# A change to a kernel

A Trainium2 kernel in raw Bass. Each change is traced through the code before it is run; then its result is given, and at the end why.

## The inputs

From the reference program:

~~~python
kernel_name = 'mk_gnn_preln_d2_gnn_r8_4a36c8'
~~~

The reference program's inputs, by name, type and shape:

~~~text
x: float32 [6250, 128]
src: int32 [100000]
dst: int32 [100000]
edge_type_16: int32 [100000]
L0_gnn_basis1: float32 [8, 128, 128]
L0_gnn_w_comp1: float32 [16, 8]
L0_gnn_loop_w1: float32 [128, 128]
L0_gnn_bias1: float32 [128]
L0_gnn_basis2: float32 [8, 128, 128]
L0_gnn_w_comp2: float32 [16, 8]
L0_gnn_loop_w2: float32 [128, 128]
L0_gnn_bias2: float32 [128]
L1_gnn_W1: float32 [128, 128]
L1_gnn_a1_src: float32 [4, 32]
L1_gnn_a1_dst: float32 [4, 32]
L1_gnn_b1: float32 [128]
L1_gnn_g1: float32 [128]
L1_gnn_beta1: float32 [128]
L1_gnn_W2: float32 [128, 128]
L1_gnn_a2_src: float32 [4, 32]
L1_gnn_a2_dst: float32 [4, 32]
L1_gnn_b2: float32 [128]
L1_gnn_g2: float32 [128]
L1_gnn_beta2: float32 [128]
~~~

## The kernel

This version passes the check below. Parts that the changes do not touch are left out, as marked.

~~~python
import concourse.bass as bass
from concourse import mybir
from contextlib import ExitStack
N = 6250
E = 100000
D = 128
NR = 16
NBAS = 8
P = 128
NW = 49
NPAD = NW * P
LASTROWS = N - (NW - 1) * P
RF = 112
TPR = 7
RL = TPR * P
NT = RF * TPR
NS = 832
CH = 32
NC = NS // CH
CW = 136
GR = 96
SR = 64
TG = 64
SRR = 16
NROW = NPAD + P
FIRST = 96
EVERY = 9
NK = (NS - 1 - FIRST) // EVERY + 1
TAIL = 2
NKP = 96
NSG = 16
BIG = 1.0e30
EPS = 1e-5
class Tok:
    def __init__(self, eng, fn, after):
        self.eng, self.fn, self.after = eng, fn, after
        self.sem = None
        self.load = False
        self.value = None
        self.needed = False
class Queue:
    def __init__(self):
        self.ops = {k: [] for k in "vatgs"}
        self.dma_count = {}
        self.chained = "vag"
    def do(self, eng, fn, *after, alone=False):
        t = Tok(eng, fn, [a for a in after if a is not None])
        if eng in self.chained and not alone:
            t.after += [x for x in self.ops[eng][-1:] if x.sem is None and not x.load]
        self.ops[eng].append(t)
        for a in t.after:
            a.needed = True
        return t
    def dma(self, eng, fn, sem, *after):
        t = self.do(eng, fn, *after, alone=True)
        t.sem = sem
        self.dma_count[sem] = self.dma_count.get(sem, 0) + 16
        t.value = self.dma_count[sem]
        return t
    def number(self):
        for ops in self.ops.values():
            n = 0
            for t in ops:
                if t.sem is None and t.needed:
                    n += 1
                    t.value = n
    def emit(self, eng, e, sems, dsems):
        seen = {}
        for t in self.ops[eng]:
            for a in t.after:
                sem = dsems[a.sem] if a.sem is not None else sems[a.eng]
                key = a.sem if a.sem is not None else a.eng
                if seen.get(key, 0) < a.value:
                    e.wait_ge(sem, a.value)
# ... lines 75 to 78 left out
            elif t.needed:
                ins.then_inc(sems[eng], 1)
def build(nc, I, out, dbg=None):
    f32 = mybir.dt.float32
    i32 = mybir.dt.int32
    ALU = mybir.AluOpType
    ACT = mybir.ActivationFunctionType
    q = Queue()
    ctx = ExitStack()
    with ctx:
        def sb(name, shape, dt=f32):
            return ctx.enter_context(nc.sbuf_tensor(name, shape, dt))
        Tt = [nc.dram_tensor(f"Ttab{l}", [NR * NROW, D], f32).ap() for l in range(2)]
        T2 = [nc.dram_tensor(f"Gtab{l}", [NPAD, 132], f32).ap() for l in range(2)]
        X1D = nc.dram_tensor("X1D", [NPAD, D], f32).ap()
        AC = sb("AC", [P, 51 * CW])
        XW = sb("XW", [P, 50 * CW])
        Gr = sb("Gr", [P, GR * CW])
        Sr = sb("Sr", [P, SR * P])
        SRC = sb("SRC", [P, NS], i32)
        GID = sb("GID", [P, NS], i32)
        DL = sb("DL", [P, NS])
        DST = sb("DST", [P, NS])
        IL = sb("IL", [P, NS])
        OFF = sb("OFF", [1, NS], i32)
        OFT = sb("OFT", [1, NS], i32)
        OF3 = sb("OF3", [1, NS], i32)
        flag = sb("flag", [1, 1], i32)
        CONT = sb("CONT", [1, NS + 1])
        PFR = sb("PFR", [1, NS])
        PBR = sb("PBR", [1, NS])
# ... lines 110 to 113 left out
        hn = sb("hn", [P, 2, P])
        hT = sb("hT", [P, 2, P])
        lw = [sb(f"lw{l}", [P, P]) for l in range(2)]
        rb = [sb(f"rb{l}", [P, P]) for l in range(2)]
# ... lines 118 to 131 left out
        nb = sb("nb", [P, NW])
        bf16 = mybir.dt.bfloat16
        identb = sb("identb", [P, P], bf16)
        A3 = sb("A3", [P, 50 * 12], bf16)
# ... lines 136 to 139 left out
        LL = sb("LL", [1, 132])
        FF = sb("FF", [1, 132])
        PF = sb("PF", [1, 132])
        PB = sb("PB", [1, 132])
        ST = sb("ST", [1, 132])
        SB = sb("SB", [1, 132])
        left = sb("left", [1, 1], i32)
        CC = sb("CC", [1, 2, P])
# ... lines 148 to 151 left out
        B = [ctx.enter_context(nc.psum_tensor(f"B{i}", [P, 512], f32)) for i in range(8)]
        esem = {k: ctx.enter_context(nc.semaphore(f"done_{k}")) for k in "vatgs"}
        dsem = {}
        def dma_sem(name):
            dsem[name] = ctx.enter_context(nc.semaphore(name))
            return name
# ... lines 158 to 172 left out
        FL = RL
        hold = sb("hold", [P, 4 * RL + 48])
        sbf = hold[:, 0:512].bitcast(bf16).rearrange("p (i e) -> p i e", i=2)
        sts = hold[:, 512:1024].bitcast(bf16).rearrange("p (i e) -> p i e", i=2)
        FB, MM, zz, dc = (hold[:, 1024 + 256 * k:1280 + 256 * k].rearrange("p (i e) -> p i e", i=2) for k in range(4))
        dx = hold[:, 2048:2304]
        penF, penL, ads = (hold[:, 2304 + 128 * k:2432 + 128 * k] for k in range(3))
        rl = Gr[:, NPAD:NPAD + 2048].rearrange("p (i j e) -> p i j e", i=2, j=2)
        fin = Gr[:, NPAD + 2048:NPAD + 2048 + 6 * NW * 4].rearrange("p (k e) -> p k e", k=3)
# ... lines 182 to 189 left out
        spb = [XW[0:RF, 6144 + k * 64:6144 + k * 64 + 64] for k in range(0)] + [
            hold[0:RF, k * (RL // 2):(k + 1) * (RL // 2)].bitcast(bf16) for k in range(6)]
        spi = hold[0:RF, 3 * RL:4 * RL].bitcast(i32)
        wbi = hold[0:RF, 4 * RL:4 * RL + 7].bitcast(i32)
        wbf = hold[0:RF, 4 * RL + 7:4 * RL + 14]
        wb2 = hold[0:RF, 4 * RL + 14:4 * RL + 28].bitcast(bf16)
        slb = hold[0:RF, 4 * RL + 28:4 * RL + 32].bitcast(bf16)
        sli = hold[0:RF, 4 * RL + 32:4 * RL + 39].bitcast(i32)
        i_src, i_dst, i_rel = I["src"], I["dst"], I["edge_type_16"]
        m_f = [q.do("v", lambda e, t=t, v=v: e.memset(t, v)) for t, v in ((fsi, 0), (fdi, N), (fri, 0), (fni, N))]
        s_flat = dma_sem("flat")
        ld_flat = None
        REST = E - (RF - 1) * RL
        for t, src, o, m in ((fsi, i_src, 0, m_f[0]), (fdi, i_dst, 0, m_f[1]), (fri, i_rel, 0, m_f[2]), (fni, i_dst, 1, m_f[3])):
            r = REST - o
            q.dma("s", lambda e, t=t, src=src, o=o: e.dma_start(
                t[0:RF - 1, :], src[o:o + (RF - 1) * RL].rearrange("(p j) -> p j", j=RL)), s_flat, m)
            ld_flat = q.dma("s", lambda e, t=t, src=src, o=o, r=r: e.dma_start(
                t[RF - 1:RF, 0:r], src[o + (RF - 1) * RL:E].rearrange("(p j) -> p j", p=1)), s_flat, m)
        s_par = dma_sem("params")
        s_x = dma_sem("x")
# ... lines 211 to 214 left out
        par = {}
        def load(eng, name, dst, src):
            par[name] = q.dma(eng, lambda e: e.dma_start(dst, src), dma_sem(f"p_{name}"))
        def row(ap):
            return ap.partition_broadcast(P)
        def col(ap):
            return ap.rearrange("(p a) -> p a", a=1)
# ... lines 222 to 235 left out
        Wd = [nc.dram_tensor(f"Wrel{l}", [NR, P, P], f32).ap() for l in range(2)]
# ... lines 237 to 241 left out
        def mix():
            mb = q.do("v", lambda e: e.tensor_reduce(out=mkb, in_=ident[:, :].rearrange("p (b h) -> p b h", b=NBAS),
                                                     axis=mybir.AxisListType.X, op=ALU.add), c_ident)
            mh = q.do("v", lambda e: e.tensor_reduce(out=mkh, in_=ident[:, :].rearrange("p (b h) -> p h b", b=NBAS),
                                                     axis=mybir.AxisListType.X, op=ALU.add))
            w3 = hn[:, 0, :].rearrange("p (r b) -> p r b", b=NBAS)
            free = {}
            put = []
            for l in range(2):
                t = q.do("v", lambda e, l=l: e.tensor_tensor(
                    w3, wc[:, l, :].rearrange("p (r b) -> p r b", b=NBAS), mkb.unsqueeze(1).to_broadcast([P, NR, NBAS]), ALU.mult),
                    mh, par[f"wc{l + 1}"])
                t = q.do("v", lambda e, l=l: e.tensor_reduce(out=wcb[l], in_=w3, axis=mybir.AxisListType.X, op=ALU.add), t)
                t = q.do("v", lambda e, l=l: e.tensor_tensor(
                    wdg[l].rearrange("p (r h) -> p r h", h=16), wcb[l].unsqueeze(2).to_broadcast([P, NR, 16]),
                    mkh.unsqueeze(1).to_broadcast([P, NR, 16]), ALU.mult), t)
                for k in range(4):
                    half, c, bk = k // 2, k % 2, (0, 2, 3, 4)[k]
                    stage = Sr[:, l * 2048 + half * 1024 + c * 512:l * 2048 + half * 1024 + c * 512 + 512]
                    mm = q.do("t", lambda e, l=l, half=half, c=c, bk=bk: e.matmul(
                        B[bk][:, :], wdg[l][:, half * P:(half + 1) * P], bas[l][:, c * 512:(c + 1) * 512], start=True, stop=True),
                        t, par[f"bas{l + 1}"], free.get(bk))
                    ev = q.do("a", lambda e, stage=stage, bk=bk: e.copy(stage, B[bk][:, :]), mm, alone=True)
                    free[bk] = ev
                    if c == 1:
                        put.append(q.dma("a", lambda e, l=l, half=half: e.dma_start(
                            Wd[l][half * 8:half * 8 + 8].rearrange("r (h k) o -> (r h) (k o)", h=16),
                            Sr[:, l * 2048 + half * 1024:l * 2048 + (half + 1) * 1024]), s_wd, ev, free[(0, 2, 3, 4)[k - 1]]))
            for l in range(2):
                t_wall[l] = q.dma("a", lambda e, l=l: e.dma_start(wall[l], Wd[l].rearrange("r i o -> i r o")), s_wl, put[-1])
            t_wall[0] = t_wall[1]
        t_wall = [None, None]
        def layer_stats(src, *after):
            ts = [q.do("v", lambda e, w=w: e.bn_stats(st6[:, w, :], src(w)), *after, alone=True) for w in range(NW)]
            for w in range(NW):
                t = q.do("v", lambda e, w=w: e.bn_aggr(mv[:, w, :], st6[:, w, :]), ts[w], alone=True)
            t = q.do("v", lambda e: e.tensor_scalar(out=rstd[:, :], in0=mv[:, :, 1], scalar1=EPS, scalar2=None, op0=ALU.add), t)
            t = q.do("a", lambda e: e.sqrt(rstd[:, :], rstd[:, :]), t)
            t = q.do("v", lambda e: e.reciprocal(rstd[:, :], rstd[:, :]), t)
            return q.do("v", lambda e: e.scalar_tensor_tensor(out=nb[:, :], in0=mv[:, :, 0], scalar=-1.0, in1=rstd[:, :], op0=ALU.mult, op1=ALU.mult), t)
        mix()
        t_stats = layer_stats(lambda w: acw[:, w, 0:D], ld_x)
        c_ios = q.do("g", lambda e: e.iota(iosS, pattern=[[1, NS]], base=0, channel_multiplier=0,
                                           allow_small_or_imprecise_dtypes=True))
        c_tri = q.do("g", lambda e: e.affine_select(
            out=tri, in_=ones[0:RF, 0:RF], compare_op=ALU.is_gt, fill=0.0, base=0,
            pattern=[[1, RF]], channel_multiplier=-1), c_ones)
        c_sli = q.do("g", lambda e: e.iota(sli, pattern=[[1, TPR]], base=0, channel_multiplier=TPR))
        def flat3(x):
            return x.rearrange("p (b e) -> p b e", b=TPR)
        t_dF = q.do("v", lambda e: e.tensor_copy(dF, fdi), ld_flat)
        t_tF = q.do("v", lambda e: e.tensor_copy(tF, fni))
        t = q.do("v", lambda e: e.tensor_tensor(lF, dF, tF, ALU.is_gt), t_tF)
        t = q.do("v", lambda e: e.tensor_reduce(out=small[:, 0:1], in_=lF, axis=mybir.AxisListType.X, op=ALU.add), t)
        t = q.do("t", lambda e: e.matmul(B[1][0:1, 0:1], small[:, 0:1], ones[0:RF, 0:1], start=True, stop=True), t, c_ones)
        t_flag = q.do("v", lambda e: e.tensor_copy(flag[0:1, 0:1], B[1][0:1, 0:1]), t)
        f_db, f_k, f_rk = (Gr[0:RF, 9904 + k * RL:9904 + (k + 1) * RL] for k in range(3))
        f_lt = Gr[0:RF, 9904 + 3 * RL:9904 + 3 * RL + RF]
        f_eq = Gr[0:RF, 9904 + 3 * RL + RF:9904 + 3 * RL + 2 * RF]
        f_t, f_j, f_x = sF, gF, lF
        f_cmp = Sr[0:RF, 0:8 * RL].bitcast(mybir.dt.bfloat16).rearrange("p (j e) -> p j e", j=16)
        f_part = hold[0:RF, 0:16]
        f_one = hold[0:RF, 16:20].bitcast(i32)
        s_const, s_ready, s_row, s_rank, s_sc, s_back = (
            ctx.enter_context(nc.semaphore(f"sort_{n}")) for n in ("const", "ready", "row", "rank", "scatter", "back"))
        SRT = [nc.dram_tensor(f"sorted{k}", [RF * RL + 1, 1], i32).ap() for k in range(3)]
        def rank(e):
            flagged = e.alloc_register("unsorted")
            e.reg_load(flagged, flag[0:1, 0:1])
            with e.If_ne(flagged, 0):
                e.memset(f_rk, 0.0)
                e.tensor_scalar(out=f_x, in0=dF, scalar1=1024.0, scalar2=None, op0=ALU.mult)
                e.memset(f_db.bitcast(i32), N)
                e.drain()
                e.wait_ge(s_const, 1)
                def one_row(r):
                    e.sem_inc(s_ready, 1)
                    e.wait_ge(s_row, 16)
                    e.sem_clear(s_row)
                    e.tensor_copy(f_k, f_db.bitcast(i32))
                    e.drain()
                    e.scalar_tensor_tensor(out=f_k, in0=f_k, scalar=1024.0, in1=f_j, op0=ALU.mult, op1=ALU.add)
                    e.scalar_tensor_tensor(out=f_t, in0=f_j, scalar=f_eq[:, bass.ds(r, 1)], in1=f_x, op0=ALU.mult, op1=ALU.add)
                    e.drain()
                    e.tensor_scalar(out=f_t, in0=f_t, scalar1=f_lt[:, bass.ds(r, 1)], scalar2=None, op0=ALU.add)
                    e.drain()
                    for g in range(RL // 16):
                        e.tensor_tensor(f_cmp, f_k.unsqueeze(1).to_broadcast([RF, 16, RL]),
                                        f_t[:, 16 * g:16 * g + 16].unsqueeze(2).to_broadcast([RF, 16, RL]), ALU.is_lt)
                        e.drain()
                        e.tensor_reduce(out=f_part, in_=f_cmp, axis=mybir.AxisListType.X, op=ALU.add)
                        e.drain()
                        e.tensor_tensor(f_rk[:, 16 * g:16 * g + 16], f_rk[:, 16 * g:16 * g + 16], f_part, ALU.add)
                        e.drain()
                with e.Fori(0, RF - 1) as r:
                    one_row(r)
                e.memset(f_db.bitcast(i32), N)
                e.drain()
                one_row(RF - 1)
                e.tensor_copy(f_k.bitcast(i32), f_rk)
                e.drain()
                e.sem_inc(s_rank, 1)
            return e.nop()
        def rows(e):
            flagged = e.alloc_register("unsorted")
            e.reg_load(flagged, flag[0:1, 0:1])
            with e.If_ne(flagged, 0):
                with e.Fori(0, RF - 1) as r:
                    e.wait_ge(s_ready, 1)
                    e.sem_clear(s_ready)
                    e.dma_start(f_db.bitcast(i32), i_dst[bass.ds(r * RL, RL)].partition_broadcast(RF)).then_inc(s_row, 16)
                e.wait_ge(s_ready, 1)
                e.sem_clear(s_ready)
                e.dma_start(f_db[:, 0:REST].bitcast(i32), i_dst[(RF - 1) * RL:E].partition_broadcast(RF)).then_inc(s_row, 16)
            return e.nop()
        def reorder(e):
            flagged = e.alloc_register("unsorted")
            e.reg_load(flagged, flag[0:1, 0:1])
            with e.If_ne(flagged, 0):
                e.iota(f_j, pattern=[[1, RL]], base=0, channel_multiplier=0, allow_small_or_imprecise_dtypes=True)
                e.memset(f_lt, 0.0)
                e.memset(f_eq, 0.0)
                e.drain()
                e.affine_select(out=f_lt, in_=f_lt, compare_op=ALU.is_ge, fill=1000.0, base=0, pattern=[[1, RF]], channel_multiplier=-1)
                e.affine_select(out=f_eq, in_=f_eq, compare_op=ALU.not_equal, fill=1.0, base=0, pattern=[[-1, RF]], channel_multiplier=1)
                e.drain()
                e.sem_inc(s_const, 1)
                e.wait_ge(s_rank, 1)
                with e.Fori(0, RL) as j:
                    for k, x in enumerate((f_k.bitcast(i32), fsi, fdi, fri)):
                        e.tensor_copy(f_one[:, k:k + 1], x[:, bass.ds(j, 1)])
                    e.drain()
                    for k in range(3):
                        e.indirect_dma_start(out=SRT[k][0:RF * RL, :], out_offset=bass.IndirectOffsetOnAxis(ap=f_one[:, 0:1], axis=0),
                                             in_=f_one[:, 1 + k:2 + k], in_offset=None).then_inc(s_sc, 16)
                    e.drain()
                e.dma_start(SRT[1][RF * RL:RF * RL + 1, :], fdi[RF - 1:RF, RL - 1:RL]).then_inc(s_sc, 16)
                e.wait_ge(s_sc, 16 * (3 * RL + 1))
                for t, k, o in ((fsi, 0, 0), (fdi, 1, 0), (fri, 2, 0), (fni, 1, 1)):
                    e.dma_start(t, SRT[k][o:o + RF * RL, :].rearrange("(p j) a -> p (j a)", j=RL)).then_inc(s_back, 16)
                e.wait_ge(s_back, 64)
            return e.nop()
        q.do("s", rows, t_flag)
        t_rank = q.do("v", rank, t_flag)
        t_sorted = q.do("g", reorder, t_flag, t_flag)
        HS = NS // 2
        AV, CNT, PWK = SB[0:1, 0:NKP], ST[0:1, 0:NKP + 1], LL[0:1, 0:NKP]
        ORD, OWR, ODR = (x[0:1, 0:NKP].bitcast(i32) for x in (FF, PF, PB))
        RSTA, RSTD = (CC[0:1, k, 0:NW].bitcast(i32) for k in range(2))
        hsl = [slice(0, HS), slice(HS, NS)]
        tabs = {}
        def split(k, src_i, src_f):
            ti, th, tl = spi, spb[2 * k], spb[2 * k + 1]
            a = q.do("v", lambda e: e.tensor_scalar(out=ti, in0=src_i, scalar1=7, scalar2=7, op0=ALU.arith_shift_right, op1=ALU.arith_shift_left), t_sorted)
            b = q.do("v", lambda e: e.tensor_copy(th, ti), a)
            return q.do("v", lambda e: e.tensor_tensor(tl, src_f, th, ALU.subtract), b)
        def tables():
            t_dF = q.do("v", lambda e: e.tensor_copy(dF, fdi), t_sorted)
# ... lines 400 to 423 left out
            for b in range(TPR):
                t1 = q.do("v", lambda e, b=b: e.tensor_scalar(
                    out=selt, in0=iosS[0:RF, :], scalar1=cs[:, b:b + 1], scalar2=None, op0=ALU.is_ge), t_ce, c_ios)
                pm.append(q.do("v", lambda e, b=b: e.scalar_tensor_tensor(
                    out=Pm[:, b, :], in0=iosS[0:RF, :], scalar=ce[:, b:b + 1], in1=selt, op0=ALU.is_lt, op1=ALU.mult), t1))
                yield
            yield
# ... lines 431 to 435 left out
            for b0, b1 in ((0, 4), (4, TPR)):
                for b in range(b0, b1):
                    mm = q.do("t", lambda e, b=b, b0=b0: e.transpose(B[7][:, (b - b0) * RF:(b - b0 + 1) * RF], flat3(gF)[:, b, :], ident[0:RF, 0:RF]),
                              t_gF, tabs.get("b7"), c_ident, t_rs)
                tabs["GID"] = tabs["b7"] = q.do("a", lambda e, b0=b0, b1=b1: e.copy(
                    gid3[:, b0:b1, :], B[7][:, 0:(b1 - b0) * RF].rearrange("p (b t) -> p b t", b=b1 - b0)), mm)
            s1 = q.do("v", lambda e: e.tensor_scalar(out=sli, in0=sli, scalar1=TG - 1, scalar2=None, op0=ALU.bitwise_and), c_sli)
            t_slb = q.do("v", lambda e: e.tensor_copy(slb[:, 0:TPR], sli), s1)
            w1 = q.do("v", lambda e: e.tensor_scalar(out=wbi, in0=wb, scalar1=1024.0, scalar2=None, op0=ALU.add), t_wb)
            w2 = q.do("v", lambda e: e.tensor_scalar(out=wbi, in0=wbi, scalar1=7, scalar2=7, op0=ALU.arith_shift_right, op1=ALU.arith_shift_left), w1)
            w3 = q.do("v", lambda e: e.tensor_copy(wb2[:, 0:7], wbi), w2)
            w4 = q.do("v", lambda e: e.tensor_scalar(out=wbf, in0=wb, scalar1=1024.0, scalar2=None, op0=ALU.add), w3)
            w5 = q.do("v", lambda e: e.tensor_tensor(wb2[:, 7:14], wbf, wb2[:, 0:7], ALU.subtract), w4)
            yield
            def select(parts, evac, *after):
                ev = None
                for h in range(2):
                    mm = None
                    for n, lhs in enumerate(parts):
                        for b in range(TPR):
                            mm = q.do("t", lambda e, b=b, h=h, lhs=lhs, n=n: e.matmul(
                                B[7][:, 0:HS], lhs(b), Pm[:, b, h * HS:(h + 1) * HS],
                                start=(n == 0 and b == 0), stop=(n == len(parts) - 1 and b == TPR - 1)),
                                tabs.get("b7"), pm[b], *after)
                    ev = tabs["b7"] = evac(h, mm)
                return ev
            def f3(x):
                return lambda b: flat3(x)[:, b, :]
            def wpart(k):
                return lambda b: wb2[:, k + b:k + b + 1].to_broadcast([RF, P])
            tabs["DST"] = select([f3(spb[0]), f3(spb[1])], lambda h, mm: q.do(
                "a", lambda e: e.copy(DST[:, hsl[h]], B[7][:, 0:HS]), mm), sp[0])
            yield
            def w_evac(h, mm):
                t = q.do("v", lambda e: e.scalar_tensor_tensor(out=DL[:, hsl[h]], in0=B[7][:, 0:HS], scalar=-1024.0,
                                                               in1=iosS[:, hsl[h]], op0=ALU.add, op1=ALU.add), mm, c_ios)
                t2 = q.do("v", lambda e: e.tensor_scalar(out=PFR[0:1, hsl[h]], in0=DL[0:1, hsl[h]], scalar1=float(NW),
                                                         scalar2=float(CW), op0=ALU.min, op1=ALU.mult), t)
                q.do("v", lambda e: e.tensor_copy(OFF[0:1, hsl[h]], PFR[0:1, hsl[h]]), t2)
                tabs["W"] = q.do("v", lambda e: e.tensor_scalar(out=PBR[0:1, hsl[h]], in0=DL[0:1, hsl[h]], scalar1=float(NW), scalar2=None, op0=ALU.min), t)
                t3 = q.do("v", lambda e: e.tensor_scalar(out=OF3[0:1, hsl[h]], in0=DL[0:1, hsl[h]], scalar1=float(NW),
                                                         scalar2=12.0, op0=ALU.min, op1=ALU.mult), t)
                q.do("v", lambda e: e.scalar_tensor_tensor(out=DL[:, hsl[h]], in0=DL[:, hsl[h]], scalar=-float(P),
                                                           in1=DST[:, hsl[h]], op0=ALU.mult, op1=ALU.add), t3, tabs["DST"])
                return t
            tabs["OFF"] = select([wpart(0), wpart(7)], w_evac, w5)
            tabs["DL"] = q.ops["v"][-1]
            yield
            tabs["OFT"] = select([lambda b: slb[:, b:b + 1].to_broadcast([RF, P])], lambda h, mm: q.do(
                "a", lambda e: e.mul(OFT[0:1, hsl[h]], B[7][0:1, 0:HS], float(P)), mm), t_slb)
            t = q.do("v", lambda e: e.memset(AV, float(NW)), tabs["W"])
# ... lines 487 to 494 left out
            t = q.do("v", lambda e: e.tensor_scalar(out=ODR, in0=PWK, scalar1=float(NW), scalar2=float(P), op0=ALU.min, op1=ALU.mult), t)
            t = q.do("v", lambda e: e.tensor_scalar(out=left[:, :], in0=CNT[:, NK + TAIL:NK + TAIL + 1], scalar1=-1.0, scalar2=float(NW), op0=ALU.mult, op1=ALU.add), t)
            t = q.do("v", lambda e: e.tensor_scalar(out=PWK[:, 0:NW], in0=iota[0:1, 0:NW], scalar1=CNT[:, NK + TAIL:NK + TAIL + 1], scalar2=float(NW), op0=ALU.add, op1=ALU.min), t, c_iota)
            t = q.do("v", lambda e: e.tensor_scalar(out=RSTA, in0=PWK[:, 0:NW], scalar1=float(CW), scalar2=None, op0=ALU.mult), t)
            tabs["slots"] = q.do("v", lambda e: e.tensor_scalar(out=RSTD, in0=PWK[:, 0:NW], scalar1=float(P), scalar2=None, op0=ALU.mult), t)
            yield "early"
            tabs["SRC"] = select([f3(spb[2]), f3(spb[3])], lambda h, mm: q.do(
                "a", lambda e: e.copy(SRC[:, hsl[h]], B[7][:, 0:HS]), mm), sp[1])
            yield
            tabs["IL"] = select([f3(lb)], lambda h, mm: q.do("a", lambda e: e.copy(IL[:, hsl[h]], B[7][:, 0:HS]), mm), c1)
            yield
            kl = PBR
            t_kl = None
            for h in range(2):
                mm = q.do("t", lambda e, h=h: e.matmul(B[7][0:1, 0:HS], ident[:, P - 1:P], DST[:, hsl[h]], start=True, stop=True),
                          tabs["b7"], tabs["DST"], c_ident)
                t_kl = tabs["b7"] = q.do("a", lambda e, h=h: e.copy(kl[0:1, hsl[h]], B[7][0:1, 0:HS]), mm, tabs["slots"])
            yield
            t1 = q.do("v", lambda e: e.memset(CONT[:, :], -BIG))
            t2 = q.do("v", lambda e: e.tensor_tensor(PFR[:, :], kl[:, :], DST[0:1, :], ALU.not_equal), t_kl, tabs["DST"])
            t3 = q.do("v", lambda e: e.tensor_tensor(CONT[:, 1:NS], kl[:, 0:NS - 1], DST[0:1, 1:NS], ALU.not_equal), t1)
            t3 = q.do("v", lambda e: e.tensor_scalar(out=CONT[:, 1:NS], in0=CONT[:, 1:NS], scalar1=-BIG, scalar2=None, op0=ALU.mult), t3)
            t4 = q.do("v", lambda e: e.scalar_tensor_tensor(out=PBR[:, :], in0=PFR[:, :], scalar=-BIG, in1=CONT[:, 1:NS + 1], op0=ALU.mult, op1=ALU.add), t3, t2)
            tabs["rows"] = q.do("v", lambda e: e.scalar_tensor_tensor(out=PFR[:, :], in0=PFR[:, :], scalar=-BIG, in1=CONT[:, 0:NS], op0=ALU.mult, op1=ALU.add), t4)
            for l in range(2):
                for k, n in enumerate(("as", "ad")):
                    a0 = q.do("v", lambda e, l=l, k=k: e.tensor_scalar(out=ab[:, l, 4 * k:4 * k + 4], in0=hm[:, :], scalar1=acol[:, l, k:k + 1],
                                                                       scalar2=None, op0=ALU.mult), par[n + str(l + 1)], c_hm)
                a1 = q.do("t", lambda e, l=l: e.transpose(B[7][:, 0:P], wx[l][:, 0:P], ident[:, :]), par[f"wx{l + 1}"], c_ident, tabs["b7"])
                a2 = q.do("a", lambda e, l=l: e.copy(wt[:, l, :], B[7][:, 0:P]), a1)
                a3 = q.do("t", lambda e, l=l: e.matmul(B[7][:, 0:8], wt[:, l, :], ab[:, l, :], start=True, stop=True), a2, a0)
                tabs["b7"] = q.do("a", lambda e, l=l: e.copy(wx[l][:, P:CW], B[7][:, 0:8]), a3)
                t_wx.append(tabs["b7"])
                q.do("v", lambda e, l=l: e.tensor_scalar(out=nbe[:, l:l + 1], in0=gcol[:, l, 2:3], scalar1=-1.0, scalar2=None, op0=ALU.mult), par[f"be{l + 1}"])
                yield
        t_wx = []
        hn_read = [None, None]
        hT_read = [None, None]
        bT_read = [None, None]
        def transposed(w, t_h):
            j = w % 2
            a = q.do("t", lambda e: e.transpose(B[5 + j][:, 0:P], hn[:, j, :], ident[:, :]), t_h, bT_read[j], c_ident)
            hn_read[j] = a
            bT_read[j] = q.do("v", lambda e: e.tensor_copy(hT[:, j, :], B[5 + j][:, 0:P]), a, hT_read[j], alone=True)
            return bT_read[j]
        gtok = []
        def tile(t, tab, *after):
            n = len(gtok)
            gtok.append(q.dma("g", lambda e: e.indirect_dma_start(
                out=Gr[:, t % TG * P:(t % TG + 1) * P], out_offset=None, in_=tab[:, :],
                in_offset=bass.IndirectOffsetOnAxis(ap=GID[:, t:t + 1], axis=0)),
                sg[n % NSG], gtok[n - NSG] if n >= NSG else None, *after))
        def gather(s, tab, idx, width, *after):
            n = len(gtok)
            gtok.append(q.dma("g", lambda e: e.indirect_dma_start(
                out=Gr[:, (s % GR) * CW:(s % GR) * CW + width], out_offset=None, in_=tab[:, :],
                in_offset=bass.IndirectOffsetOnAxis(ap=idx[:, s:s + 1], axis=0)),
                sg[n % NSG], gtok[n - NSG] if n >= NSG else None, *after))
        vregs = {}
        pregs = {}
        def load_offs(eng, regs, key, tab, s0, n, *after):
            def fn(e):
                if key not in regs:
                    regs[key] = [e.alloc_register(f"{eng}{key}_{j}") for j in range(n)]
                return e.reg_load(regs[key], tab[0:1, s0:s0 + n])
            t = q.do(eng, fn, *after, alone=True)
            t.load = True
            return t
        def off(e, regs, key, j, top):
            return e.snap(regs[key][j], min_val=0, max_val=top)
        def sel(s):
            return Sr[:, (s % SR) * P:(s % SR + 1) * P]
        s_tb = [dma_sem(f"tb{j}") for j in range(3)]
        TB = [Sr[:, (j + 1) * 2048:(j + 2) * 2048] for j in range(3)]
        def selr(s):
            return Sr[:, s % SRR * P:(s % SRR + 1) * P]
        aregs, wregs, sregs = {}, {}, {}
        s_fv, s_ft, s_fd, s_fs = (ctx.enter_context(nc.semaphore(f"rest_{n}")) for n in ("vector", "tensor", "stored", "dma"))
        s_x2 = dma_sem("x2")
        maketab = tables()
        early = False
        bfree = [None] * 5
        tb_written = [None] * 3
        n5 = 0
        ready = {}
        wl = [XW[:, l * 2048:(l + 1) * 2048] for l in range(2)]
        def rows_of(l, w0):
            return Tt[l].rearrange("(r n) o -> n r o", r=NR)[w0, :, :]
        m_ac = q.do("g", lambda e: e.memset(AC[:, NW * CW:51 * CW], 0.0))
        for w in range(-1, NW):
            if w + 1 < NW:
                w1, j = w + 1, (w + 1) % 2
                th = q.do("a", lambda e, w1=w1, j=j: e.activation(
                    hn[:, j, :], acw[:, w1, 0:D], ACT.Relu, bias=nb[:, w1:w1 + 1], scale=rstd[:, w1:w1 + 1]),
                    t_stats, hn_read[j], alone=True)
                ready[w1] = transposed(w1, th)
            if w < 0:
                continue
            j = w % 2
            evs = []
            for k in range(5):
                bk = n5 % 5
                n5 += 1
                if k < 4:
                    mm = q.do("t", lambda e, k=k, j=j, bk=bk: e.matmul(
                        B[bk][:, :], hT[:, j, :], wl[0][:, k * 512:(k + 1) * 512], start=True, stop=True),
                        ready[w], bfree[bk], t_wall[0])
                    tbw = TB[w % 3][:, k * 512:(k + 1) * 512]
                    if k % 2 == 0:
                        ev = q.do("a", lambda e, tbw=tbw, bk=bk: e.copy(tbw, B[bk][:, :]), mm, tb_written[w % 3], alone=True)
                    else:
                        ev = q.do("v", lambda e, tbw=tbw, bk=bk: e.tensor_copy(tbw, B[bk][:, :]), mm, tb_written[w % 3], alone=True)
                    evs.append(ev)
                else:
                    hT_read[j] = mm = q.do("t", lambda e, j=j, bk=bk: e.matmul(B[bk][:, 0:P], hT[:, j, :], lw[0][:, :], start=True, stop=True),
                                           ready[w], bfree[bk], par["lw1"], par["rb1"])
                    ev = q.do("v", lambda e, w=w, bk=bk: e.tensor_tensor(acw[:, w, 0:D], B[bk][:, 0:P], rb[0][:, :], ALU.add), mm, alone=True)
                bfree[bk] = ev
            t_init = ev
            tb_written[w % 3] = q.dma("s", lambda e, w=w: e.dma_start(
                rows_of(0, slice(w * P, (w + 1) * P)), TB[w % 3].rearrange("p (r o) -> p r o", r=NR)), s_tb[w % 3], *evs)
            if w == 0:
                for l in range(2):
                    tb_written[0] = q.dma("s", lambda e, l=l: e.dma_start(
                        rows_of(l, slice(NPAD, NROW)), TB[0].rearrange("p (r o) -> p r o", r=NR)), s_tb[0], *evs)
            if w >= 1 and not early:
                early = next(maketab) == "early"
        while not early:
            early = next(maketab) == "early"
        before = tb_written + [tabs["GID"], tabs["DL"], tabs["OFF"], tabs["OFT"], t_init, c_iota, m_ac]
        def onward(k, *after):
            global_n = k * 5
            if k % 8 == 0:
                load_offs("a", aregs, "turn", ORD, k, 8, tabs["slots"])
                load_offs("v", wregs, "turn", OWR, k, 8, tabs["slots"])
                load_offs("s", sregs, "turn", ODR, k, 8, tabs["slots"])
            j, tb = k % 2, TB[k % 3]
            th = q.do("a", lambda e: e.activation(hn[:, j, :], AC[:, bass.ds(off(e, aregs, "turn", k % 8, 50 * CW), P)], ACT.Relu),
                      *after, hn_read[j], alone=True)
            yield
            rd = transposed(k, th)
            yield
            evs = []
            for i in range(5):
                bk = 3 + (global_n + i) % 2
                if i < 4:
                    mm = q.do("t", lambda e, i=i, bk=bk: e.matmul(
                        B[bk][:, :], hT[:, j, :], wl[1][:, i * 512:(i + 1) * 512], start=True, stop=True), rd, bfree[bk], t_wall[1])
                    tbw = tb[:, i * 512:(i + 1) * 512]
                    ev = q.do("a", lambda e, tbw=tbw, bk=bk: e.copy(tbw, B[bk][:, :]), mm, tb_written[k % 3], alone=True)
                    evs.append(ev)
                else:
                    hT_read[j] = mm = q.do("t", lambda e, bk=bk: e.matmul(B[bk][:, 0:P], hT[:, j, :], lw[1][:, :], start=True, stop=True),
                                           rd, bfree[bk], par["lw2"], par["rb2"])
                    ev = chain[0] = q.do("v", lambda e, bk=bk: e.tensor_tensor(
                        AC[:, bass.ds(off(e, wregs, "turn", k % 8, NW * CW), P)], B[bk][:, 0:P], rb[1][:, :], ALU.add), mm, chain[0], alone=True)
                bfree[bk] = ev
                yield
            tb_written[k % 3] = q.dma("s", lambda e: e.dma_start(
                rows_of(1, bass.ds(off(e, sregs, "turn", k % 8, NPAD), P)), tb.rearrange("p (r o) -> p r o", r=NR)), s_tb[k % 3], tb_written[(k - 1) % 3], *evs)
        def rest(e, body):
            flagged = e.alloc_register("windows_left")
            e.reg_load(flagged, left[0:1, 0:1])
            with e.If_ne(flagged, 0):
                ra, rd = e.alloc_register("rest_window"), e.alloc_register("rest_rows")
                with e.Fori(0, NW) as i:
                    body(e, i, ra, rd)
            return e.nop()
        def rest_vector(e, i, ra, rd):
            def turn():
                e.wait_ge(s_ft, 1)
                e.sem_clear(s_ft)
# ... lines 667 to 669 left out
            turn()
            e.tensor_copy(hT[:, 0, :], B[5][:, 0:P]).then_inc(s_fv, 1)
            for k in range(4):
                turn()
# ... lines 674 to 680 left out
        def rest_tensor(e, i, ra, rd):
            def turn():
                e.wait_ge(s_fv, 1)
                e.sem_clear(s_fv)
            turn()
            e.transpose(B[5][:, 0:P], hn[:, 0, :], ident[:, :]).then_inc(s_ft, 1)
            for k in range(4):
                turn()
                e.matmul(B[3][:, :], hT[:, 0, :], wl[1][:, k * 512:(k + 1) * 512], start=True, stop=True).then_inc(s_ft, 1)
            turn()
            e.matmul(B[3][:, 0:P], hT[:, 0, :], lw[1][:, :], start=True, stop=True).then_inc(s_ft, 1)
        def rest_store(e, i, ra, rd):
            e.reg_load(rd, RSTD[0:1, bass.ds(i, 1)])
            e.wait_ge(s_fd, 1)
            e.sem_clear(s_fd)
            e.dma_start(rows_of(1, bass.ds(e.snap(rd, min_val=0, max_val=NPAD), P)),
                        TB[0].rearrange("p (r o) -> p r o", r=NR)).then_inc(s_fs, 16)
        chain = [t_init]
        last_acc = None
        LOOK, LAG = 8, 2
        for L in range(2):
            if L == 1:
                X0 = XW[:, 0:NW * P].rearrange("p (w f) -> p w f", f=P)
                m_x = q.do("v", lambda e: e.memset(X0[:, NW - 1, :], 0.0), hT_read[0], hT_read[1], t_rest)
                q.dma("s", lambda e: e.dma_start(
                    X0[:, 0:NW - 1, :], I["x"][0:(NW - 1) * P, :].rearrange("(w p) f -> p w f", p=P)), s_x2, hT_read[0], hT_read[1], t_rest)
                ld_x2 = q.dma("s", lambda e: e.dma_start(X0[0:LASTROWS, NW - 1, :], I["x"][(NW - 1) * P:N, :]), s_x2, m_x)
            mains = {}
# ... lines 709 to 711 left out
            for s in range(-LOOK, NS + LAG):
                sn = s + LOOK
                if sn < NT:
                    tile(sn, Tt[L], mains.get(sn - TG + NS - NT), *(before if sn == 0 else []))
                if sn < NS:
                    built[sn] = q.do("v", lambda e, sn=sn: e.tensor_scalar(
                        out=selr(sn), in0=iota[:, :], scalar1=DL[:, sn:sn + 1], scalar2=None, op0=ALU.is_equal),
                        mains.get(sn - SRR), *(before if sn == 0 else []), alone=True)
                if 0 <= s < NS:
                    bk = s % 3
                    if s % 16 == 0:
                        load_offs("t", pregs, s % 32 // 16, OFT, s, 16, tabs["OFT"])
                    def main(e, s=s, bk=bk):
                        o = off(e, pregs, s % 32 // 16, s % 16, (TG - 1) * P)
                        return e.matmul(B[bk][:, 0:P], selr(s), Gr[:, bass.ds(o, P)], start=True, stop=True)
                    mains[s] = q.do("t", main, built[s], gtok[L * NT + min(s, NT - 1)], accs.get(s - 3), *([x for x in bfree if x] if s < 3 else []))
                sa = s - LAG
                if sa >= 0:
                    if sa % 16 == 0:
                        load_offs("v", vregs, sa % 32 // 16, OFF, sa, 16, tabs["OFF"])
                    def add(e, s=sa, bk=sa % 3):
                        a = AC[:, bass.ds(off(e, vregs, s % 32 // 16, s % 16, NW * CW), P)]
                        return e.tensor_tensor(a, a, B[bk][:, 0:P], ALU.add)
# ... lines 735 to 745 left out
            if L == 0:
# ... lines 747 to 750 left out
                for k in range(NK, NK + TAIL):
                    for _ in onward(k, chain[0]):
                        pass
                after = [chain[0], tabs["slots"]] + bfree[3:5] + bT_read + hT_read + tb_written
                q.do("s", lambda e: rest(e, rest_store), tabs["slots"])
                q.do("t", lambda e: rest(e, rest_tensor), tabs["slots"])
                t_rest = q.do("v", lambda e: rest(e, rest_vector), *after)
                before = tb_written + [t_rest]
        X1 = Gr[:, 0:NW * P].rearrange("p (w f) -> p w f", f=P)
        t_x1 = []
# ... lines 761 to 772 left out
        OT = Gr[:, 0:NPAD]
        TM = Sr[:, 0:NW * P]
# ... lines 775 to 780 left out
        CK = [(4 * k, min(4 * k + 4, NW)) for k in range(13)]
        final = []
        t_hT = {}
        for L in range(2):
            n = str(L + 1)
            bfree = [None] * 3
            t2w = []
            xws = {}
            def project(w, lhsT, *after, L=L, bfree=bfree, t2w=t2w, xws=xws):
                bk = w % 3
                mm = q.do("t", lambda e: e.matmul(B[bk][:, 0:CW], lhsT, wx[L][:, :], start=True, stop=True),
                          bfree[bk], t_wx[L], m_xw, *after)
                if w % 2 == 0:
                    ev = q.do("a", lambda e: e.copy(xww[:, w, :], B[bk][:, 0:CW]), mm, alone=True)
                else:
                    ev = q.do("v", lambda e: e.tensor_copy(xww[:, w, :], B[bk][:, 0:CW]), mm, alone=True)
                xws[w] = bfree[bk] = ev
                if w % 7 == 6:
                    t2w.append(q.dma("s", lambda e: e.dma_start(
# ... lines 800 to 802 left out
            if L == 0:
                ready = {}
                for w in range(-1, NW):
                    if w + 1 < NW:
                        w1, j = w + 1, (w + 1) % 2
                        th = q.do("a", lambda e, w1=w1, j=j: e.activation(
                            hn[:, j, :], X1[:, w1, :], ACT.Relu, bias=nb[:, w1:w1 + 1], scale=rstd[:, w1:w1 + 1]), t_stats, hn_read[j], alone=True)
                        ready[w1] = transposed(w1, th)
                    if w >= 0:
                        hT_read[w % 2] = project(w, hT[:, w % 2, :], ready[w])
                m_ac = q.do("g", lambda e: e.memset(AC[:, :], 0.0), t_x1[-1])
                free = [th, st_x1]
            else:
                for w in range(NW):
                    mm = project(w, OT[:, w * P:(w + 1) * P], t_hT[w // 4])
# ... lines 818 to 832 left out
            def G3(c, a, b):
                o = (c * CH) % GR
                return Gr[:, o * CW:(o + CH) * CW].rearrange("p (s c) -> p s c", c=CW)[:, :, a:b]
            def prep(c, L=L, st=st, mains=mains, start=start, m_r=m_r, t_a3=t_a3):
                c0 = c * CH
                for s in range(c0, c0 + CH):
                    gather(s, T2[L], SRC, 132, mains.get(s - GR), *(start if s == 0 else []))
                gl = gtok[-NSG:]
                cast, tran, evac = {}, {}, {}
                for k in range(12):
                    if k < 8:
                        for s in range(c0 + 4 * k, c0 + 4 * k + 4):
                            st["built"][s] = q.do("v", lambda e, s=s: e.tensor_scalar(
                                out=sel(s), in0=iota[:, :], scalar1=DL[:, s:s + 1], scalar2=None, op0=ALU.is_equal),
                                mains.get(s - SR), *(start if s == 0 else []), alone=s > 0)
                    g = k - 1
                    if 0 <= g < 8:
# ... lines 850 to 868 left out
                            def fn(e, g=g, j=j):
                                m = 4 * g + j
                                return e.matmul(B[5][:, 12 * m:12 * m + 12], sts[:, g % 2, j * P:(j + 1) * P],
                                                A3[:, bass.ds(off(e, pregs, g // 4, 4 * (g % 4) + j, 12 * NW), 12)], start=True, stop=True)
# ... lines 873 to 947 left out
            def weigh(c, k, st=st):
                def fn(e):
                    g = G3(c, 0, 128)[:, 8 * k:8 * k + 8, :].rearrange("p s (h f) -> p s h f", h=4)
                    w = G3(c, 128, 132)[:, 8 * k:8 * k + 8, :].unsqueeze(3).to_broadcast([P, 8, 4, 32])
                    return e.tensor_tensor(g, g, w, ALU.mult)
                st["y"][(c, k)] = q.do("v", fn, st["ee"][c], *gtok[t0 + c * CH + 8 * k:t0 + c * CH + 8 * k + 8], alone=True)
# ... lines 954 to 958 left out
                    def scale(e, k):
                        o = off(e, vregs, 0, 0, NW * CW)
                        if k == 0:
                            a = AC[:, bass.ds(o, P)].rearrange("p (h f) -> p h f", h=4)
                            return e.tensor_tensor(a, a, scs[:, :].unsqueeze(2).to_broadcast([P, 4, 32]), ALU.mult)
                        a = AC[:, bass.ds(o + P, 4)]
                        return e.tensor_tensor(a, a, scs[:, :], ALU.mult)
                    q.do("v", lambda e: scale(e, 0), st["sc"][s // CH], after, m_ac, alone=True)
                    after = st["scr"] = q.do("v", lambda e: scale(e, 1), alone=True)
                def fn(e, bk=s % 3):
                    a = AC[:, bass.ds(off(e, vregs, s % 32 // 16, s % 16, NW * CW), CW)]
                    return e.tensor_tensor(a, a, B[bk][:, 0:CW], ALU.add)
# ... lines 971 to 973 left out
            LAG = 2
# ... lines 975 to 998 left out
            F = lambda k: fin[:, k, :].rearrange("p (a w h) -> p a w h", a=2, h=4)
# ... lines 1000 to 1013 left out
            O = acw[:, 0:NW, 0:D]
            X4 = xww[:, 0:NW, 0:D].rearrange("p w (h f) -> p w h f", h=4)
            def four(x, a, b):
                return x[:, a:b].unsqueeze(3).to_broadcast([P, b - a, 4, 32])
# ... lines 1018 to 1037 left out
            if L == 1:
                XS = Sr[:, 0:NW * P].rearrange("p (w f) -> p w f", f=P)
# ... lines 1040 to 1068 left out
        def _(e):
            q.emit("v", e, esem, dsem)
        @block.scalar
        def _(e):
            q.emit("a", e, esem, dsem)
        @block.tensor
        def _(e):
            q.emit("t", e, esem, dsem)
        @block.gpsimd
        def _(e):
            q.emit("g", e, esem, dsem)
        @block.sync
        def _(e):
            q.emit("s", e, esem, dsem)
_INS = ['x', 'src', 'dst', 'edge_type_16', 'L0_gnn_basis1', 'L0_gnn_w_comp1', 'L0_gnn_loop_w1', 'L0_gnn_bias1',
# ... lines 1084 to 1086 left out
def kernel(**inputs):
# ... lines 1088 to 1092 left out
    for name in _INS:
        a = np.ascontiguousarray(inputs[name])
        arrays[f"in_{name}"] = a
        args[name] = nc.dram_tensor(f"in_{name}", a.shape, mybir.dt.from_np(a.dtype), kind="ExternalInput").ap()
    out = nc.dram_tensor("out", (N, D), mybir.dt.float32, kind="ExternalOutput").ap()
# ... lines 1098 to 1101 left out
~~~

## The check

Each version is built for the chip and then run in the instruction-level simulator with its race detector on. The run must end, and the outputs must be finite and agree with the reference within bounds. A version can fail by a data race, a semaphore race, a deadlock, NaN or inf, wrong values, a read of memory that it has not written, or a refusal by the build. The simulator fills memory that was never written with NaN and refuses most reads of bytes that still belong to an earlier tile.

## Change 1, to the kernel above

~~~diff
--- before.py
+++ after.py
@@ -531,11 +531,12 @@
         hn_read = [None, None]
         hT_read = [None, None]
         bT_read = [None, None]
-        def transposed(w, t_h):
+        def transposed(w, t_h, eng="v"):
             j = w % 2
             a = q.do("t", lambda e: e.transpose(B[5 + j][:, 0:P], hn[:, j, :], ident[:, :]), t_h, bT_read[j], c_ident)
             hn_read[j] = a
-            bT_read[j] = q.do("v", lambda e: e.tensor_copy(hT[:, j, :], B[5 + j][:, 0:P]), a, hT_read[j], alone=True)
+            cp = (lambda e: e.tensor_copy(hT[:, j, :], B[5 + j][:, 0:P])) if eng == "v" else (lambda e: e.copy(hT[:, j, :], B[5 + j][:, 0:P]))
+            bT_read[j] = q.do(eng, cp, a, hT_read[j], alone=True)
             return bT_read[j]
         gtok = []
         def tile(t, tab, *after):
@@ -587,7 +588,7 @@
                 th = q.do("a", lambda e, w1=w1, j=j: e.activation(
                     hn[:, j, :], acw[:, w1, 0:D], ACT.Relu, bias=nb[:, w1:w1 + 1], scale=rstd[:, w1:w1 + 1]),
                     t_stats, hn_read[j], alone=True)
-                ready[w1] = transposed(w1, th)
+                ready[w1] = transposed(w1, th, "a")
             if w < 0:
                 continue
             j = w % 2
@@ -600,10 +601,7 @@
                         B[bk][:, :], hT[:, j, :], wl[0][:, k * 512:(k + 1) * 512], start=True, stop=True),
                         ready[w], bfree[bk], t_wall[0])
                     tbw = TB[w % 3][:, k * 512:(k + 1) * 512]
-                    if k % 2 == 0:
-                        ev = q.do("a", lambda e, tbw=tbw, bk=bk: e.copy(tbw, B[bk][:, :]), mm, tb_written[w % 3], alone=True)
-                    else:
-                        ev = q.do("v", lambda e, tbw=tbw, bk=bk: e.tensor_copy(tbw, B[bk][:, :]), mm, tb_written[w % 3], alone=True)
+                    ev = q.do("a", lambda e, tbw=tbw, bk=bk: e.copy(tbw, B[bk][:, :]), mm, tb_written[w % 3], alone=True)
                     evs.append(ev)
                 else:
                     hT_read[j] = mm = q.do("t", lambda e, j=j, bk=bk: e.matmul(B[bk][:, 0:P], hT[:, j, :], lw[0][:, :], start=True, stop=True),
~~~

### Trace

1. The hunks.
 - `transposed` gains `eng="v"`; the copy of B[5+j] into hT[:, j, :] runs on VectorE or, with "a", on ScalarE.
 - The layer-0 table loop calls `transposed(w1, th, "a")`, so `ready[w1]` is now a done_a value.
 - All four evacuations of B[k] into `TB[w % 3]` become ScalarE copies; the k=4 add into `acw` stays on VectorE.

2. Legality. `e.copy(hT, B[5+j])` is ScalarE reading fp32 PSUM and writing fp32 SBUF [128,128]; the TB copies are [128,512] fp32, one bank. The Trainium skill's PSUM page lets ScalarE read PSUM. The k=0 and k=2 copies already had this form. No shape or byte total grows.

3. Can the queues lock? ScalarE order at w=0 is th(0), hT copy(0), th(1), hT copy(1), then four evacuations. hT copy(1) needs transpose(1), issued on TensorE before the w=0 matmuls. At w=2 the hT copy of window 3 (j=1) needs `hT_read[1]`, the k=4 matmul of window 1, which is earlier on TensorE and waits for bank 4's VectorE add of window 0. At w=48 no new transpose is made. Every printed dependency names an earlier token, so this move adds no cycle.

4. hT and B[5+j] reuse. transpose(w1) waits `bT_read[j]`, now a ScalarE token, and the hT copy waits `hT_read[j]`. The later `onward` calls use "v", and their transpose waits the last ScalarE `bT_read`; the VectorE copy follows that transpose. Reuse of these buffers is covered.

5. TB reuse. Each ScalarE copy waits `tb_written[w % 3]`; the store waits `*evs`, four done_a values. For w=3, TB[0] waits its two extra pad stores from w=0 through the s_tb count. Covered between windows.

6. First use of the banks at w=0: `n5` is 0..4, so k maps to bank k, and `bfree = [None] * 5`. Who used them before? `mix` used banks `(0, 2, 3, 4)[k]`; its evacuations feed `put`, then `t_wall[0]`, which the matmuls await. Those four close.

7. Bank 1: `e.matmul(B[1][0:1, 0:1], small[:, 0:1], ones...)` writes it, and `t_flag = q.do("v", ... e.tensor_copy(flag[0:1, 0:1], B[1][0:1, 0:1]), t)` reads it on VectorE. The w=0, k=1 matmul rewrites B[1] with waits `ready[w], bfree[bk], t_wall[0]`. Is it behind `t_flag`? Before, `ready[0]` was a VectorE token queued after `t_flag`, so its done_v value exceeded `t_flag`'s and the wait implied it. Now `ready[0]` is ScalarE: it follows transpose(0), which follows th(0), which follows `t_stats`. `t_stats` is created before the flag reduction, so its done_v value is smaller. `t_wall[0]` follows only `mix`; `bfree[1]` is None. `tables()` is a generator not advanced until w=1, so it adds nothing here. No printed wait orders the VectorE read of B[1] before the TensorE write. The same bank and quadrant are involved, a pair for which the PSUM page of the Trainium skill demands ordering.

8. `rank` shares the loss. It sits on VectorE after `t_flag`, and when flagged uses `f_cmp = Sr[0:RF, 0:8 * RL]`, fp32 columns 0..7167. TB[0] is Sr columns 2048..4095, TB[1] 4096..6143, TB[2] 6144..8191. The old done_v `ready[0]` came after `rank`, holding back the first matmul and so every TB copy. Now ScalarE at w=0 can write TB[0] while VectorE still compares in `f_cmp`. Its waits are mm and `tb_written[0]` = None. Whether this branch executes depends on the dst order, but the missing order is the same.

9. Do later windows recover it? Bank 4 at w=1 awaits the VectorE k=4 add, queued after `rank`; that is after window 0's bank-1 matmul and TB[0] copies have already been released. It closes nothing for w=0.

10. Weighing. The B[1] overwrite is unordered regardless of the flag; the TB/f_cmp overlap comes in addition with unsorted input and could also spoil ranks. Timing may let the one-element `t_flag` copy finish first, yet an ordering-based detector would still report the pair. The forecast is a data race, on B[1] or on Sr.

Verdict before the run: it fails with a data race (chance of passing: 8 in 100).

### Result

The version failed with a data race.

~~~text
PsumBankConflict: PSUM bank conflict (core 0): PE WRITE(B1) and the earlier DVE READ(B1) both use PSUM bank 1, partitions 0-31, and nothing orders them: the earlier instruction is DVE instruction #119 and engine PE is only synchronized with DVE instructions through #118.
Prior Instruction I-246 : DVE TensorCopy wait:S[done_v]>=70 out=[dt.int32@flag_set:[[1, 1], [1, 1]]] in=[dt.float32@B1_set:[[512, 1], [1, 1]]]  update:S[done_v]++1
Current Instruction I-47058 :  PE Matmult out=[dt.float32@B1_set:[[512, 128], [1, 512]]] in=[dt.float32@XW_set+512:[[6800, 128], [1, 512]], dt.float32@hT_set:[[256, 128], [1, 128]]] start_tensor_calc=True stop_tensor_calc=True tile_size=(128, 128) tile_position=(0, 0)  update:S[done_t]++1
~~~

## Trying a fix

Step 7 found it: DVE #119 is the `t_flag` copy, PE's coverage stops at #118, and the second matmul is the w=0, k=1 write to B1. Step 8's `rank`/`f_cmp` loss must close too, so the matmuls should await `t_rank`, which is chained behind `t_flag`.

~~~diff
--- before.py
+++ after.py
@@ -600,5 +600,5 @@
                     mm = q.do("t", lambda e, k=k, j=j, bk=bk: e.matmul(
                         B[bk][:, :], hT[:, j, :], wl[0][:, k * 512:(k + 1) * 512], start=True, stop=True),
-                        ready[w], bfree[bk], t_wall[0])
+                        ready[w], bfree[bk], t_wall[0], t_rank)
                     tbw = TB[w % 3][:, k * 512:(k + 1) * 512]
                     ev = q.do("a", lambda e, tbw=tbw, bk=bk: e.copy(tbw, B[bk][:, :]), mm, tb_written[w % 3], alone=True)
~~~

The w=0 matmuls now follow `t_rank`, so the B1 read is finished and, through `mm`, every ScalarE write into `TB` follows the use of `f_cmp`. No cycle arises: `ready[0]` formerly stood behind `rank` too. `t_rank` gains a counted done_v increment on its nop, the form `t_rest` already has. The remaining risk is an order lost in left-out lines, such as a bank used inside `tables`; it is judged smaller than the cure. Chance of passing: 84 in 100.

The patched version passed the check.

The run confirms that waiting for `t_rank` removes the reported conflict with no deadlock; it does not show whether the flagged branch ran, and the patched version was not run on a chip. The patch cures the fault and keeps the ScalarE copies. The increment on the nop is sound here: `rank` first waits for `t_flag`, and its flagged branch drains VectorE after its last compute instruction. It gives up overlap of the first table matmuls with `rank`; waits on `t_flag` for bank 1 and on `t_rank` for the `TB` copies would be narrower.

## Why change 1 failed

Two engines on one PSUM bank and quadrant must be ordered, by the message and the Trainium skill's PSUM page. Queue order behind one VectorE token had protected both the bank and the `Sr` scratch.

By that page the chip does not arbitrate: an overlap raises PSUM_COLLISION and spoils reads. An early matmul could also overwrite the count that selects the sort branch. A run on a chip can go wrong, depending on timing; none was made.

The trace in hindsight. The forecast was right, and by the real cause. Step 7 decided it; steps 7 and 8 hold. Step 7 did not mention that PE's own flag matmul carries DVE knowledge up to the reduce, one short of the read. The result settles the B[1] doubt of step 10. The `f_cmp` overlap of step 8 was not reported; it follows from the code when the flag is set, and the patched version orders it with `t_rank`. No decisive step rested on left-out lines.

To carry over. When a copy moves to another engine, list what its old completion token implied through that engine's queue order, here an earlier PSUM read and a scratch user. Check that each first user of the bank or buffer still waits for them.
